# Two-slot scratch and completion waits in the ScalarE one-hot builder of a DLRM tower kernel

A Trainium2 kernel in raw Bass, reviewed for correctness before it was run.

## The reference

~~~python
import numpy as np
import jax
import jax.numpy as jnp
def _softmax(x, axis=-1):
    return jax.nn.softmax(x, axis=axis)
def _gelu(x):
    return jax.nn.gelu(x, approximate=True)
def _silu(x):
    return jax.nn.silu(x)
def _sigmoid(x):
    return jax.nn.sigmoid(x)
def _layernorm(x, axis=-1, eps=1e-05):
    m = jnp.mean(x, axis=axis, keepdims=True)
    v = jnp.var(x, axis=axis, keepdims=True)
    return (x - m) / jnp.sqrt(v + eps)
def _scatter_add(tgt, idx, src, axis=0):
    return tgt.at[idx].add(src)
def _segment_sum(src, seg, n):
    return jax.ops.segment_sum(src, seg, n)
kernel_name = 'mk_dlrm_tower_d1_rec_r8_cfe735'
def setup_inputs(seed: int=0):
    np.random.seed(seed)
    _w = jnp.asarray
    def _rec_inputs():
        import jax
        import jax.numpy as jnp
        _tk = jax.random.key(seed)
        dense_ctx = jax.random.normal(jax.random.fold_in(_tk, 190), (512, 16), jnp.float32)
        ids = jnp.stack([jax.random.randint(jax.random.fold_in(_tk, 200 + f), (512,), 0, v, jnp.int32) for f, v in enumerate([1250, 125000, 12500, 12500, 12500, 125000, 125000, 12500, 1000, 1250, 1250, 125000, 1250, 1000, 1000, 12500, 125000, 1250, 12500, 125000, 1000, 125000, 1250, 1250, 125000, 1250, 12500, 125000, 125000, 1250, 125000, 12500, 125000, 125000, 1250, 125000, 1000, 1000, 12500, 12500, 12500, 12500, 1000, 1250, 1000, 1250, 1000, 1250, 1000, 12500])], axis=1)
        tbl_0 = 0.05 * jax.random.normal(jax.random.fold_in(_tk, 500 + 0), (1250, 16), jnp.float32)
        tbl_1 = 0.05 * jax.random.normal(jax.random.fold_in(_tk, 500 + 1), (125000, 16), jnp.float32)
        tbl_2 = 0.05 * jax.random.normal(jax.random.fold_in(_tk, 500 + 2), (12500, 16), jnp.float32)
        tbl_3 = 0.05 * jax.random.normal(jax.random.fold_in(_tk, 500 + 3), (12500, 16), jnp.float32)
        tbl_4 = 0.05 * jax.random.normal(jax.random.fold_in(_tk, 500 + 4), (12500, 16), jnp.float32)
        tbl_5 = 0.05 * jax.random.normal(jax.random.fold_in(_tk, 500 + 5), (125000, 16), jnp.float32)
        tbl_6 = 0.05 * jax.random.normal(jax.random.fold_in(_tk, 500 + 6), (125000, 16), jnp.float32)
        tbl_7 = 0.05 * jax.random.normal(jax.random.fold_in(_tk, 500 + 7), (12500, 16), jnp.float32)
        tbl_8 = 0.05 * jax.random.normal(jax.random.fold_in(_tk, 500 + 8), (1000, 16), jnp.float32)
        tbl_9 = 0.05 * jax.random.normal(jax.random.fold_in(_tk, 500 + 9), (1250, 16), jnp.float32)
        tbl_10 = 0.05 * jax.random.normal(jax.random.fold_in(_tk, 500 + 10), (1250, 16), jnp.float32)
        tbl_11 = 0.05 * jax.random.normal(jax.random.fold_in(_tk, 500 + 11), (125000, 16), jnp.float32)
        tbl_12 = 0.05 * jax.random.normal(jax.random.fold_in(_tk, 500 + 12), (1250, 16), jnp.float32)
        tbl_13 = 0.05 * jax.random.normal(jax.random.fold_in(_tk, 500 + 13), (1000, 16), jnp.float32)
        tbl_14 = 0.05 * jax.random.normal(jax.random.fold_in(_tk, 500 + 14), (1000, 16), jnp.float32)
        tbl_15 = 0.05 * jax.random.normal(jax.random.fold_in(_tk, 500 + 15), (12500, 16), jnp.float32)
        tbl_16 = 0.05 * jax.random.normal(jax.random.fold_in(_tk, 500 + 16), (125000, 16), jnp.float32)
        tbl_17 = 0.05 * jax.random.normal(jax.random.fold_in(_tk, 500 + 17), (1250, 16), jnp.float32)
        tbl_18 = 0.05 * jax.random.normal(jax.random.fold_in(_tk, 500 + 18), (12500, 16), jnp.float32)
        tbl_19 = 0.05 * jax.random.normal(jax.random.fold_in(_tk, 500 + 19), (125000, 16), jnp.float32)
        tbl_20 = 0.05 * jax.random.normal(jax.random.fold_in(_tk, 500 + 20), (1000, 16), jnp.float32)
        tbl_21 = 0.05 * jax.random.normal(jax.random.fold_in(_tk, 500 + 21), (125000, 16), jnp.float32)
        tbl_22 = 0.05 * jax.random.normal(jax.random.fold_in(_tk, 500 + 22), (1250, 16), jnp.float32)
        tbl_23 = 0.05 * jax.random.normal(jax.random.fold_in(_tk, 500 + 23), (1250, 16), jnp.float32)
        tbl_24 = 0.05 * jax.random.normal(jax.random.fold_in(_tk, 500 + 24), (125000, 16), jnp.float32)
        tbl_25 = 0.05 * jax.random.normal(jax.random.fold_in(_tk, 500 + 25), (1250, 16), jnp.float32)
        tbl_26 = 0.05 * jax.random.normal(jax.random.fold_in(_tk, 500 + 26), (12500, 16), jnp.float32)
        tbl_27 = 0.05 * jax.random.normal(jax.random.fold_in(_tk, 500 + 27), (125000, 16), jnp.float32)
        tbl_28 = 0.05 * jax.random.normal(jax.random.fold_in(_tk, 500 + 28), (125000, 16), jnp.float32)
        tbl_29 = 0.05 * jax.random.normal(jax.random.fold_in(_tk, 500 + 29), (1250, 16), jnp.float32)
        tbl_30 = 0.05 * jax.random.normal(jax.random.fold_in(_tk, 500 + 30), (125000, 16), jnp.float32)
        tbl_31 = 0.05 * jax.random.normal(jax.random.fold_in(_tk, 500 + 31), (12500, 16), jnp.float32)
        tbl_32 = 0.05 * jax.random.normal(jax.random.fold_in(_tk, 500 + 32), (125000, 16), jnp.float32)
        tbl_33 = 0.05 * jax.random.normal(jax.random.fold_in(_tk, 500 + 33), (125000, 16), jnp.float32)
        tbl_34 = 0.05 * jax.random.normal(jax.random.fold_in(_tk, 500 + 34), (1250, 16), jnp.float32)
        tbl_35 = 0.05 * jax.random.normal(jax.random.fold_in(_tk, 500 + 35), (125000, 16), jnp.float32)
        tbl_36 = 0.05 * jax.random.normal(jax.random.fold_in(_tk, 500 + 36), (1000, 16), jnp.float32)
        tbl_37 = 0.05 * jax.random.normal(jax.random.fold_in(_tk, 500 + 37), (1000, 16), jnp.float32)
        tbl_38 = 0.05 * jax.random.normal(jax.random.fold_in(_tk, 500 + 38), (12500, 16), jnp.float32)
        tbl_39 = 0.05 * jax.random.normal(jax.random.fold_in(_tk, 500 + 39), (12500, 16), jnp.float32)
        tbl_40 = 0.05 * jax.random.normal(jax.random.fold_in(_tk, 500 + 40), (12500, 16), jnp.float32)
        tbl_41 = 0.05 * jax.random.normal(jax.random.fold_in(_tk, 500 + 41), (12500, 16), jnp.float32)
        tbl_42 = 0.05 * jax.random.normal(jax.random.fold_in(_tk, 500 + 42), (1000, 16), jnp.float32)
        tbl_43 = 0.05 * jax.random.normal(jax.random.fold_in(_tk, 500 + 43), (1250, 16), jnp.float32)
        tbl_44 = 0.05 * jax.random.normal(jax.random.fold_in(_tk, 500 + 44), (1000, 16), jnp.float32)
        tbl_45 = 0.05 * jax.random.normal(jax.random.fold_in(_tk, 500 + 45), (1250, 16), jnp.float32)
        tbl_46 = 0.05 * jax.random.normal(jax.random.fold_in(_tk, 500 + 46), (1000, 16), jnp.float32)
        tbl_47 = 0.05 * jax.random.normal(jax.random.fold_in(_tk, 500 + 47), (1250, 16), jnp.float32)
        tbl_48 = 0.05 * jax.random.normal(jax.random.fold_in(_tk, 500 + 48), (1000, 16), jnp.float32)
        tbl_49 = 0.05 * jax.random.normal(jax.random.fold_in(_tk, 500 + 49), (12500, 16), jnp.float32)
        _rk = jax.random.fold_in(_tk, 7)
        W_top1 = 0.0283866 * jax.random.normal(jax.random.fold_in(_tk, 801), (1241, 512), jnp.float32)
        W_top2 = 0.0441942 * jax.random.normal(jax.random.fold_in(_tk, 802), (512, 256), jnp.float32)
        W_top3 = 0.0625 * jax.random.normal(jax.random.fold_in(_tk, 803), (256, 1), jnp.float32)
        b_top1 = jnp.zeros((512,), jnp.float32)
        b_top2 = jnp.zeros((256,), jnp.float32)
        return (dense_ctx, ids, tbl_0, tbl_1, tbl_2, tbl_3, tbl_4, tbl_5, tbl_6, tbl_7, tbl_8, tbl_9, tbl_10, tbl_11, tbl_12, tbl_13, tbl_14, tbl_15, tbl_16, tbl_17, tbl_18, tbl_19, tbl_20, tbl_21, tbl_22, tbl_23, tbl_24, tbl_25, tbl_26, tbl_27, tbl_28, tbl_29, tbl_30, tbl_31, tbl_32, tbl_33, tbl_34, tbl_35, tbl_36, tbl_37, tbl_38, tbl_39, tbl_40, tbl_41, tbl_42, tbl_43, tbl_44, tbl_45, tbl_46, tbl_47, tbl_48, tbl_49, W_top1, b_top1, W_top2, b_top2, W_top3)
    dense_ctx, ids, tbl_0, tbl_1, tbl_2, tbl_3, tbl_4, tbl_5, tbl_6, tbl_7, tbl_8, tbl_9, tbl_10, tbl_11, tbl_12, tbl_13, tbl_14, tbl_15, tbl_16, tbl_17, tbl_18, tbl_19, tbl_20, tbl_21, tbl_22, tbl_23, tbl_24, tbl_25, tbl_26, tbl_27, tbl_28, tbl_29, tbl_30, tbl_31, tbl_32, tbl_33, tbl_34, tbl_35, tbl_36, tbl_37, tbl_38, tbl_39, tbl_40, tbl_41, tbl_42, tbl_43, tbl_44, tbl_45, tbl_46, tbl_47, tbl_48, tbl_49, W_top1, b_top1, W_top2, b_top2, W_top3 = _rec_inputs()
    def _L0_rec_setup():
        import jax, jax.numpy as jnp
        import numpy as np
        _NUM_FIELDS = 50
        _I_IDX, _J_IDX = np.triu_indices(_NUM_FIELDS, k=1)
        key = jax.random.key(seed)
        x = jax.random.normal(key, (2048, _NUM_FIELDS, 16), dtype=jnp.float32)
        return {'x': x}
    _L0_rec_all = _L0_rec_setup()
    _L0_rec_in = {k: v for k, v in _L0_rec_all.items() if k in ()}
    del _L0_rec_all
    return {'dense_ctx': dense_ctx, 'ids': ids, 'tbl_0': tbl_0, 'tbl_1': tbl_1, 'tbl_2': tbl_2, 'tbl_3': tbl_3, 'tbl_4': tbl_4, 'tbl_5': tbl_5, 'tbl_6': tbl_6, 'tbl_7': tbl_7, 'tbl_8': tbl_8, 'tbl_9': tbl_9, 'tbl_10': tbl_10, 'tbl_11': tbl_11, 'tbl_12': tbl_12, 'tbl_13': tbl_13, 'tbl_14': tbl_14, 'tbl_15': tbl_15, 'tbl_16': tbl_16, 'tbl_17': tbl_17, 'tbl_18': tbl_18, 'tbl_19': tbl_19, 'tbl_20': tbl_20, 'tbl_21': tbl_21, 'tbl_22': tbl_22, 'tbl_23': tbl_23, 'tbl_24': tbl_24, 'tbl_25': tbl_25, 'tbl_26': tbl_26, 'tbl_27': tbl_27, 'tbl_28': tbl_28, 'tbl_29': tbl_29, 'tbl_30': tbl_30, 'tbl_31': tbl_31, 'tbl_32': tbl_32, 'tbl_33': tbl_33, 'tbl_34': tbl_34, 'tbl_35': tbl_35, 'tbl_36': tbl_36, 'tbl_37': tbl_37, 'tbl_38': tbl_38, 'tbl_39': tbl_39, 'tbl_40': tbl_40, 'tbl_41': tbl_41, 'tbl_42': tbl_42, 'tbl_43': tbl_43, 'tbl_44': tbl_44, 'tbl_45': tbl_45, 'tbl_46': tbl_46, 'tbl_47': tbl_47, 'tbl_48': tbl_48, 'tbl_49': tbl_49, 'W_top1': W_top1, 'b_top1': b_top1, 'W_top2': W_top2, 'b_top2': b_top2, 'W_top3': W_top3}
def reference(dense_ctx, ids, tbl_0, tbl_1, tbl_2, tbl_3, tbl_4, tbl_5, tbl_6, tbl_7, tbl_8, tbl_9, tbl_10, tbl_11, tbl_12, tbl_13, tbl_14, tbl_15, tbl_16, tbl_17, tbl_18, tbl_19, tbl_20, tbl_21, tbl_22, tbl_23, tbl_24, tbl_25, tbl_26, tbl_27, tbl_28, tbl_29, tbl_30, tbl_31, tbl_32, tbl_33, tbl_34, tbl_35, tbl_36, tbl_37, tbl_38, tbl_39, tbl_40, tbl_41, tbl_42, tbl_43, tbl_44, tbl_45, tbl_46, tbl_47, tbl_48, tbl_49, W_top1, b_top1, W_top2, b_top2, W_top3):
    import jax
    import jax.numpy as jnp
    def _L0_rec_ref(x):
        import jax, jax.numpy as jnp
        import numpy as np
        _NUM_FIELDS = 50
        _I_IDX, _J_IDX = np.triu_indices(_NUM_FIELDS, k=1)
        gram = jnp.einsum('bid,bjd->bij', x, x)
        return gram[:, _I_IDX, _J_IDX]
    e = jnp.stack([tbl_0[ids[:, 0]], tbl_1[ids[:, 1]], tbl_2[ids[:, 2]], tbl_3[ids[:, 3]], tbl_4[ids[:, 4]], tbl_5[ids[:, 5]], tbl_6[ids[:, 6]], tbl_7[ids[:, 7]], tbl_8[ids[:, 8]], tbl_9[ids[:, 9]], tbl_10[ids[:, 10]], tbl_11[ids[:, 11]], tbl_12[ids[:, 12]], tbl_13[ids[:, 13]], tbl_14[ids[:, 14]], tbl_15[ids[:, 15]], tbl_16[ids[:, 16]], tbl_17[ids[:, 17]], tbl_18[ids[:, 18]], tbl_19[ids[:, 19]], tbl_20[ids[:, 20]], tbl_21[ids[:, 21]], tbl_22[ids[:, 22]], tbl_23[ids[:, 23]], tbl_24[ids[:, 24]], tbl_25[ids[:, 25]], tbl_26[ids[:, 26]], tbl_27[ids[:, 27]], tbl_28[ids[:, 28]], tbl_29[ids[:, 29]], tbl_30[ids[:, 30]], tbl_31[ids[:, 31]], tbl_32[ids[:, 32]], tbl_33[ids[:, 33]], tbl_34[ids[:, 34]], tbl_35[ids[:, 35]], tbl_36[ids[:, 36]], tbl_37[ids[:, 37]], tbl_38[ids[:, 38]], tbl_39[ids[:, 39]], tbl_40[ids[:, 40]], tbl_41[ids[:, 41]], tbl_42[ids[:, 42]], tbl_43[ids[:, 43]], tbl_44[ids[:, 44]], tbl_45[ids[:, 45]], tbl_46[ids[:, 46]], tbl_47[ids[:, 47]], tbl_48[ids[:, 48]], tbl_49[ids[:, 49]]], axis=1)
    z = _L0_rec_ref(e)
    z = z.reshape(z.shape[0], -1)
    h = jnp.concatenate([z, dense_ctx], axis=1)
    h = jnp.maximum(h @ W_top1 + b_top1, 0.0)
    h = jnp.maximum(h @ W_top2 + b_top2, 0.0)
    y = h @ W_top3
    return y
_drawn_inputs = setup_inputs
def setup_inputs(seed=0):
    import zlib
    import numpy as np
    out = dict(_drawn_inputs(seed))
    spreads = {'b_top1': (0.0, 0.1), 'b_top2': (0.0, 0.1)}
    factors = {'tbl_0': 5.194,
     'tbl_1': 5.133,
     'tbl_2': 4.317,
     'tbl_3': 4.329,
     'tbl_4': 4.764,
     'tbl_5': 4.834,
     'tbl_6': 4.26,
     'tbl_7': 4.505,
     'tbl_8': 4.934,
     'tbl_9': 4.732,
     'tbl_10': 4.399,
     'tbl_11': 4.782,
     'tbl_12': 4.333,
     'tbl_13': 4.519,
     'tbl_14': 4.888,
     'tbl_15': 4.597,
     'tbl_16': 4.927,
     'tbl_17': 4.387,
     'tbl_18': 4.62,
     'tbl_19': 4.872,
     'tbl_20': 4.442,
     'tbl_21': 4.658,
     'tbl_22': 4.802,
     'tbl_23': 4.651,
     'tbl_24': 4.275,
     'tbl_25': 4.503,
     'tbl_26': 4.425,
     'tbl_27': 4.958,
     'tbl_28': 4.51,
     'tbl_29': 5.003,
     'tbl_30': 5.211,
     'tbl_31': 5.676,
     'tbl_32': 4.678,
     'tbl_33': 4.458,
     'tbl_34': 5.459,
     'tbl_35': 4.473,
     'tbl_36': 4.781,
     'tbl_37': 4.456,
     'tbl_38': 4.57,
     'tbl_39': 4.355,
     'tbl_40': 4.688,
     'tbl_41': 4.655,
     'tbl_42': 4.658,
     'tbl_43': 4.423,
     'tbl_44': 4.31,
     'tbl_45': 4.79,
     'tbl_46': 4.552,
     'tbl_47': 4.17,
     'tbl_48': 4.658,
     'tbl_49': 4.716}
    for name, (base, spread) in spreads.items():
        noise = np.random.default_rng([zlib.crc32(name.encode()), seed]).standard_normal(out[name].shape)
        drawn = base * np.exp(spread * noise) if base else spread * noise
        out[name] = jnp.asarray(drawn.astype(out[name].dtype))
    for name, factor in factors.items():
        out[name] = (out[name] * factor).astype(out[name].dtype)
    return out
~~~

## The kernel before

This version failed with a data race:

~~~text
RaceCondition: Single-core race (core 0)
WRITE(apart) without proper synchronization with prior op READ(apart) which is Activation instruction #6, but this WRITE is only synchronized with Activation instructions through #5.
Prior Instruction I-1057 : ACT Activation wait:S[apart_ready]>=1 out=[dt.float32r@onehot_set:[[2048, 128], [1, 512]]] in=[dt.float32@apart_set:[[512, 128], [1, 512]], 1, -1, 0] func=ActivationFunctionType.Relu  update:S[even_ready]++1
Current Instruction I-1060 : ACT Activation out=[dt.float32@apart_set:[[512, 128], [1, 512]]] in=[dt.uint8@w1_set+1024:[[26624, 128], [1, 512]], dt.float32@const_set+201:[[205, 128], [1, 1]], 1, 0] func=ActivationFunctionType.Abs  update:S[apart_ready]++1
~~~

~~~python
import numpy as np
import concourse.bass as bass
from concourse import mybir
from contextlib import ExitStack
P = 128
FIELDS, DIM, BATCH = 50, 16, 512
GROUPS = P // DIM
LOWER = 5
LOCALS = BATCH // GROUPS
STEP = 4
STEPS = LOCALS // STEP
PER_STEP = STEP * GROUPS
GATHERED = 27
PICKED = FIELDS - GATHERED
LOW = 8
SHORT, LONG = 1000, 1250
SHORTS = 10
LONGS = PICKED - SHORTS
TABS = PICKED + LONGS
QUAD = 32
PER = 6
BATCHES = [range(g, min(g + PER, PICKED)) for g in range(0, PICKED, PER)]
LAST_ROWS = STEP * GATHERED
BLOCKS = -(-(STEPS - 1) * LAST_ROWS // P) + 1
BLOCK_OF = [-(-(k + 1) * LAST_ROWS // P) - 1 for k in range(STEPS - 1)] + [BLOCKS - 1]
AHEAD = 11
H1, H2 = 512, 256
MS = H1 // P
K1 = 13
SETS = {"A": (0, 13), "B": (13, 26), "C": (26, 39), "D": (39, 50)}
LEFT = list(range(0, 50)) + list(range(0, 13))
RIGHT = list(range(13, 50)) + list(range(26, 50))
RCOL = 64
BANDS = {"A": (0, LEFT[0:39]), "D": (39, LEFT[39:63]),
         "B": (RCOL, RIGHT[0:37]), "C": (RCOL + 37, RIGHT[37:61])}
NL, NR = len(LEFT), len(RIGHT)
COLS = 13
WL, WR = 24, 26
SPARE = 125
CHUNKS = [range(0, 4), range(4, 8), range(8, 11), range(11, 13), range(13, 14), range(14, 15), range(15, 16)]
TAB_PARTS = [slice(0, 9), slice(9, PICKED), slice(PICKED, TABS)]
def field_order(sizes):
    order = sorted(range(len(sizes)), key=lambda f: (-sizes[f], f))
    return order[:GATHERED] + sorted(order[GATHERED:], key=lambda f: (sizes[f], f))
def w1_rows(order):
    pair, n = {}, 0
    for i in range(FIELDS):
        for j in range(i + 1, FIELDS):
            pair[(i, j)] = n
            n += 1
    rows = np.full((P, K1), -1, np.int64)
    for name, (lo, hi) in SETS.items():
        first, members = BANDS[name]
        for c in range(hi - lo):
            for r, m in enumerate(members):
                a, b = order[m], order[lo + c]
                key = (min(a, b), max(a, b))
                if key in pair:
                    rows[first + r, c] = pair.pop(key)
    assert not pair
    for k in range(DIM + 1):
        rows[SPARE + k % 3, k // 3] = n + k
    return rows
C_ID, C_FOLD, C_MASK, C_Q, C_QB, C_H, C_ALL = 0, 128, 192, 200, 202, 204, 205
def constants():
    c = np.zeros((P, C_ALL), np.float32)
    p = np.arange(P)
    c[:, C_ID:C_ID + P] = np.eye(P)
    for odd in range(2):
        c[p, C_FOLD + QUAD * odd + DIM * odd + p % DIM] = 1
    c[p, C_MASK + p // DIM] = 1
    c[:, C_Q], c[:, C_Q + 1] = p, -p
    c[:, C_QB], c[:, C_QB + 1] = P + p % QUAD, -(P + p % QUAD)
    c[:, C_H] = p // DIM
    return c
def build(nc, table, idx, offs, picked_ids, tabs_in, const_in, rest_in, zrow_in, corner_in, w1_in, w2_in, b2_in,
          w3_in, scratch, out):
    fp32, f32r = mybir.dt.float32, mybir.dt.float32r
    i32, u8 = mybir.dt.int32, mybir.dt.uint8
    ALU, ACT, AX = mybir.AluOpType, mybir.ActivationFunctionType, mybir.AxisListType
    with ExitStack() as ctx:
        def sb(name, shape, dt=fp32):
            return ctx.enter_context(nc.sbuf_tensor(name, shape, dt))
        def ps(name, shape):
            return ctx.enter_context(nc.psum_tensor(name, shape, fp32))
        def sem(name):
            return ctx.enter_context(nc.semaphore(name))
        ids = sb("ids", [P, BLOCKS * GROUPS], i32)
        off = sb("off", [P, BLOCKS * GROUPS], i32)
        rows = sb("rows", [P, BLOCKS * GROUPS], i32)
        emb = sb("emb", [P, BLOCKS, GROUPS * DIM])
        const = sb("const", [P, C_ALL])
        NF = PICKED * BATCH // P
        pid = sb("pid", [P, NF], i32)
        qh32 = sb("qh32", [P, 2, NF], i32)
        qh8 = sb("qh8", [P, 2, NF], u8)
        QB = -(-LONGS // 4)
        qb = sb("qb", [P, QB, BATCH], u8)
        w1 = sb("w1", [P, K1, H1])
        qh = w1[:, :, :].rearrange("p k n -> p (k n)").bitcast(u8)[:, 0:2 * PICKED * BATCH]
        qh = qh.rearrange("p (a f b) -> p a f b", a=2, b=BATCH)
        hi = sb("hi", [P, TABS, P], f32r)
        lo = sb("lo", [P, TABS, P], f32r)
        NOH, NMK = 4, 2 * PER
        onehot = sb("onehot", [P, NOH, BATCH], f32r)
        onehot_b = sb("onehot_b", [P, 2, BATCH], f32r)
        apart = sb("apart", [P, BATCH])
        masked = sb("masked", [P, NMK, BATCH])
        flat = sb("flat", [P, (BLOCKS - 1) * P])
        xt = sb("xt", [P, STEPS, STEP, P])
        NBD = 2
        bd = sb("bd", [P, NBD, GROUPS, STEP, FIELDS])
        z = sb("z", [P, K1, BATCH])
        w2 = sb("w2", [P, MS, H2])
        b2 = sb("b2", [P, H2])
        w3 = sb("w3", [P, H2])
        h1 = sb("h1", [P, H1])
        h1s = sb("h1s", [P, MS, 64])
        h1t = sb("h1t", [P, MS, P])
        h2 = sb("h2", [P, H2])
        h2w = sb("h2w", [P, H2])
        y = sb("y", [P, len(CHUNKS)])
        tabs = z[:, :, :].rearrange("p k b -> p (k b)")[:, 0:TABS * P].rearrange("p (g x) -> p g x", x=P)
        tr = ps("tr", [P, 2, 256])
        gram = ps("gram", [P, 2, STEP, 256])
        h1p = ps("h1p", [P, H1])
        h1tp = ps("h1tp", [P, MS, P])
        h2p = ps("h2p", [P, 512])
        pick = gram[:, :, :, :].rearrange("p a b n -> p (a b n)").rearrange("p (s n) -> p s n", n=BATCH)
        sums = [h1p[:, :], h1tp[:, :, :].rearrange("p m b -> p (m b)"), h2p[:, :], h1p[:, :]]
        ids_here, rows_ready = sem("ids_here"), sem("rows_ready")
        const_here, pid_here = sem("const_here"), sem("pid_here")
        tabs_here = [sem(f"tabs_here{i}") for i in range(3)]
        split, qh_ready, scratch_ready = sem("split"), sem("qh_ready"), sem("scratch_ready")
        qh_here = [sem(f"qh_here{i}") for i in range(len(BATCHES))]
        qb_here = sem("qb_here")
        hi_ready, lo_ready = sem("hi_ready"), sem("lo_ready")
        even_ready, odd_ready, onehot_b_ready = sem("even_ready"), sem("odd_ready"), sem("onehot_b_ready")
        apart_ready = sem("apart_ready")
        picked, masked_ready = sem("picked"), sem("masked_ready")
        summed, small_ready = sem("summed"), sem("small_ready")
        rest_here, w1_here, w2_here = sem("rest_here"), sem("w1_here"), sem("w2_here")
        gathered = [sem(f"gathered{j}") for j in range(BLOCKS)]
        turned, flat_ready, xt_ready = sem("turned"), sem("flat_ready"), sem("xt_ready")
        bd_low, bd_high, h1_added = sem("bd_low"), sem("bd_high"), sem("h1_added")
        gram_ready, z_d, z_c, z_a, z_b = [sem(n) for n in ("gram_ready", "z_d", "z_c", "z_a", "z_b")]
        h1_ready, h1_copied, h1_turned, h1t_ready = sem("h1_ready"), sem("h1_copied"), sem("h1_turned"), sem("h1t_ready")
        h2_ready, h2_biased, y_ready, stored = sem("h2_ready"), sem("h2_biased"), sem("y_ready"), sem("stored")
        block = ctx.enter_context(nc.Block())
        def samples(c):
            return len(CHUNKS[c]) * PER_STEP
        def gram_at(first, n, k, width, at, cols):
            v = gram[first:first + n, k % 2, :, 0:GROUPS * width]
            return v.rearrange("p b (o j) -> p b o j", j=width)[:, :, :, at:at + cols]
        def z_at(first, n, k, cols):
            v = z[first:first + n, 0:cols, k * PER_STEP:(k + 1) * PER_STEP]
            return v.rearrange("p c (b o) -> p b o c", o=GROUPS)
        @block.gpsimd
        def _(pool):
            pool.wait_ge(rows_ready, 1)
            for k in range(BLOCKS):
                for o in range(GROUPS):
                    n = k * GROUPS + o
                    pool.indirect_dma_start(
                        out=emb[:, k, o * DIM:(o + 1) * DIM], out_offset=None, in_=table[:, :],
                        in_offset=bass.IndirectOffsetOnAxis(ap=rows[:, n:n + 1], axis=0)).then_inc(gathered[k], 16)
        @block.sync
        def _(sp):
            sp.dma_start(ids[:, :], idx).then_inc(ids_here, 16)
            sp.dma_start(off[:, :], offs).then_inc(ids_here, 16)
            sp.wait_ge(qh_ready, 1)
            sp.dma_start(scratch.rearrange("a (p x) -> p a x", p=P), qh8[:, :, :]).then_inc(scratch_ready, 16)
            sp.wait_ge(scratch_ready, 16)
            fields = scratch.rearrange("a (f b) -> a f b", b=BATCH)
            for i, f in enumerate(BATCHES):
                f = slice(f[0], f[-1] + 1)
                sp.dma_start(qh[:, :, f, :], fields[:, f, :].partition_broadcast(P)).then_inc(qh_here[i], 16)
                if i < 2:
                    sp.dma_start(tabs[:, TAB_PARTS[i + 1], :], tabs_in[:, TAB_PARTS[i + 1], :]).then_inc(tabs_here[i + 1], 16)
                if i == 0:
                    for j in range(P // QUAD):
                        own = fields[0, SHORTS + j:PICKED:4, :]
                        sp.dma_start(qb[QUAD * j:QUAD * (j + 1), 0:own.shape[0], :],
                                     own.partition_broadcast(QUAD)).then_inc(qb_here, 16)
            sp.wait_ge(lo_ready, 3)
            sp.dma_start(z[SPARE:P, :, :], rest_in).then_inc(rest_here, 16)
            sp.dma_start(z[NL:NL + 1, :, :], zrow_in).then_inc(rest_here, 16)
            sp.dma_start(z[39:NL, 11:13, :], corner_in).then_inc(rest_here, 16)
            sp.dma_start(w2[:, :, :], w2_in).then_inc(w2_here, 16)
            sp.dma_start(b2[:, :], b2_in.partition_broadcast(P)).then_inc(w2_here, 16)
            sp.dma_start(w3[:, :], w3_in.partition_broadcast(P)).then_inc(w2_here, 16)
            sp.wait_ge(masked_ready, PICKED)
            for part in (slice(0, 4), slice(4, 8), slice(8, K1)):
                sp.dma_start(w1[:, part, :], w1_in[:, part, :]).then_inc(w1_here, 16)
            for c, steps in enumerate(CHUNKS):
                sp.wait_ge(y_ready, c + 1)
                at = steps[0] * PER_STEP
                sp.dma_start(out[at:at + samples(c), :], y[0:samples(c), c:c + 1]).then_inc(stored, 16)
            sp.wait_ge(stored, 16 * len(CHUNKS))
        @block.tensor
        def _(pe):
            def pick_rows(g):
                pe.wait_ge(odd_ready if g % 2 else even_ready, g // 2 + 1)
                pe.wait_ge(lo_ready, 1 if g < 9 else 2 if g < SHORTS else 3)
                if g >= 4:
                    pe.wait_ge(masked_ready, g - 3)
                terms = [(hi, g, onehot[:, g % NOH, :]), (lo, g, onehot[:, g % NOH, :])]
                if g >= SHORTS:
                    b = g - SHORTS
                    pe.wait_ge(onehot_b_ready, b // 4 + 1)
                    terms += [(hi, PICKED + b, onehot_b[:, b // 4 % 2, :]), (lo, PICKED + b, onehot_b[:, b // 4 % 2, :])]
                for i, (part, at, moving) in enumerate(terms):
                    mm = nc.tensor.matmul(pick[:, g % 4, :], part[:, at, :], moving,
                                          start=i == 0, stop=i == len(terms) - 1)
                mm.then_inc(picked, 1)
            def add_up(t):
                n = len(BATCHES[t])
                pe.wait_ge(masked_ready, BATCHES[t][-1] + 1)
                if t == 3:
                    pe.wait_ge(small_ready, 1)
                first = t % 2 * PER
                for odd in range(2):
                    for j in range(GROUPS // 2):
                        o = 2 * j + odd
                        mm = nc.tensor.matmul(
                            sums[t][QUAD * j:QUAD * (j + 1), 0:n * LOCALS],
                            const[:, C_FOLD + QUAD * odd:C_FOLD + QUAD * (odd + 1)],
                            masked[:, first:first + n, o * LOCALS:(o + 1) * LOCALS], start=odd == 0, stop=odd == 1)
                mm.then_inc(summed, 1)
            def top1(c, blocks):
                n = samples(c)
                at = CHUNKS[c][0] * PER_STEP
                if blocks[0] == 0:
                    pe.wait_ge(z_a, CHUNKS[c][-1] + 1)
                    pe.wait_ge(z_b, CHUNKS[c][-1] + 1)
                    if c:
                        pe.wait_ge(h1_copied, c)
                    else:
                        pe.wait_ge(w1_here, 48)
                        pe.wait_ge(rest_here, 48)
                ways = P // n
                for k in blocks:
                    w = k % ways
                    mm = nc.tensor.matmul(h1p[n * w:n * (w + 1), :], z[:, k, at:at + n], w1[:, k, :],
                                          start=k < ways, stop=k + ways >= K1)
                if blocks[-1] == K1 - 1:
                    mm.then_inc(h1_ready, 1)
            def turn(c):
                pe.wait_ge(h1_copied, c + 1)
                if c:
                    pe.wait_ge(h1t_ready, c)
                for m in range(MS):
                    mm = nc.tensor.transpose(h1tp[:, m, :], h1[:, m * P:(m + 1) * P], const[:, C_ID:C_ID + P])
                mm.then_inc(h1_turned, 1)
            def top2(c):
                n = samples(c)
                if c == 0:
                    pe.wait_ge(w2_here, 48)
                else:
                    pe.wait_ge(h2_biased, c)
                pe.wait_ge(h1t_ready, c + 1)
                for m in range(MS):
                    mm = nc.tensor.matmul(h2p[0:n, 0:H2], h1t[:, m, 0:n], w2[:, m, :], start=m == 0, stop=m == MS - 1)
                mm.then_inc(h2_ready, 1)
            def turn_step(k):
                j = BLOCK_OF[k]
                if k and j == BLOCK_OF[k - 1]:
                    return
                pe.wait_ge(gathered[j], 16 * GROUPS)
                if j >= 2:
                    pe.wait_ge(flat_ready, j - 1)
                nc.tensor.transpose(tr[:, j % 2, 0:P], emb[:, j, :], const[:, C_ID:C_ID + P]).then_inc(turned, 1)
            def multiply(k):
                pe.wait_ge(bd_low, k + 1)
                pe.wait_ge(bd_high, k + 1)
                if k >= 2:
                    pe.wait_ge(z_a, k - 1)
                    pe.wait_ge(z_b, k - 1)
                for b in range(STEP):
                    nc.tensor.matmul(gram[0:NL, k % 2, b, 0:GROUPS * WL], xt[:, k, b, 0:NL],
                                     bd[:, k % NBD, :, b, FIELDS - WL:FIELDS], start=True, stop=True)
                    mm = nc.tensor.matmul(gram[RCOL:RCOL + NR, k % 2, b, 0:GROUPS * WR], xt[:, k, b, RCOL:RCOL + NR],
                                          bd[:, k % NBD, :, b, 0:WR], start=True, stop=True)
                mm.then_inc(gram_ready, 1)
            pe.wait_ge(const_here, 16)
            for g in range(PICKED):
                pick_rows(g)
                if g % PER == 1 and g > PER:
                    add_up(g // PER - 1)
            add_up(len(BATCHES) - 1)
            middle = {7: [(turn, 0)], 11: [(turn, 1)], 13: [(turn, 2), (top1, 3, range(K1))],
                      14: [(top1, 4, range(K1))], 15: [(top1, 5, range(K1))]}
            after = {4: [(top1, 0, range(0, 5))], 5: [(top1, 0, range(5, 9))], 6: [(top1, 0, range(9, K1))],
                     7: [(top2, 0)],
                     8: [(top1, 1, range(0, 5))], 9: [(top1, 1, range(5, 9))], 10: [(top1, 1, range(9, K1))],
                     11: [(top2, 1), (top1, 2, range(0, 5))], 12: [(top1, 2, range(5, K1))],
                     13: [(top2, 2), (turn, 3), (top2, 3)], 14: [(turn, 4), (top2, 4)],
                     15: [(turn, 5), (top1, 6, range(K1)), (top2, 5), (turn, 6), (top2, 6)]}
            turn_step(0)
            for k in range(STEPS):
                if k > AHEAD:
                    turn_step(k)
                elif k < AHEAD:
                    turn_step(k + 1)
                for stage, *what in middle.get(k, []):
                    stage(*what)
                multiply(k)
                for stage, *what in after.get(k, []):
                    stage(*what)
        @block.scalar
        def _(act):
            act.dma_start(pid[:, :], picked_ids).then_inc(pid_here, 16)
            act.dma_start(const[:, :], const_in).then_inc(const_here, 16)
            act.dma_start(tabs[:, TAB_PARTS[0], :], tabs_in[:, TAB_PARTS[0], :]).then_inc(tabs_here[0], 16)
            def tables(i):
                act.wait_ge(tabs_here[i], 16)
                nc.scalar.copy(hi[:, TAB_PARTS[i], :], tabs[:, TAB_PARTS[i], :]).then_inc(hi_ready, 1)
            made = [0]
            def one_hot(dst, q, minus, ready):
                n = dst.shape[0]
                nc.scalar.activation(apart[0:n, :], q, ACT.Abs, bias=const[0:n, minus:minus + 1]).then_inc(apart_ready, 1)
                made[0] += 1
                act.wait_ge(apart_ready, made[0])
                nc.scalar.activation(dst, apart[0:n, :], ACT.Relu, bias=1.0, scale=-1.0).then_inc(ready, 1)
            def place_sums(t):
                act.wait_ge(summed, t + 1)
                n, at = len(BATCHES[t]), BATCHES[t][0]
                src = sums[t][:, 0:n * LOCALS].rearrange("p (f b) -> p b f", b=LOCALS)
                for to in (GATHERED, RCOL + GATHERED - 13, RCOL + 37 + GATHERED - 26):
                    dst = xt[:, :, :, to + at:to + at + n].rearrange("p k b f -> p (k b) f")
                    cp = nc.scalar.copy(dst, src)
                cp.then_inc(small_ready, 1)
            tables(0)
            act.wait_ge(const_here, 16)
            for g in range(0, PICKED, 2):
                if g % PER == 0:
                    act.wait_ge(qh_here[g // PER], 16)
                if g in (2, 4):
                    tables(g // 2)
                if g >= SHORTS and (g - SHORTS) % 4 == 0:
                    b = (g - SHORTS) // 4
                    if b == 0:
                        act.wait_ge(qb_here, 64)
                    if b >= 2:
                        act.wait_ge(picked, SHORTS + 4 * (b - 1))
                    n = QUAD * min(4, LONGS - 4 * b)
                    one_hot(onehot_b[0:n, b % 2, :], qb[0:n, b, :], C_QB + 1, onehot_b_ready)
                if g >= NOH:
                    act.wait_ge(picked, g - NOH + 1)
                one_hot(onehot[:, g % NOH, :], qh[:, 0, g, :], C_Q + 1, even_ready)
                if g % PER == 4 and g > PER:
                    place_sums(g // PER - 1)
            for t in range(len(BATCHES)):
                if PER * (t + 1) + 4 >= PICKED:
                    place_sums(t)
            def lay_out(k):
                j = BLOCK_OF[k]
                new = k == 0 or j > BLOCK_OF[k - 1]
                if new:
                    act.wait_ge(turned, j + 1)
                if j < BLOCKS - 1:
                    if new:
                        nc.scalar.copy(flat[:, j * P:(j + 1) * P], tr[:, j % 2, 0:P]).then_inc(flat_ready, 1)
                    act.wait_ge(flat_ready, j + 1)
                    src = flat[:, k * LAST_ROWS:(k + 1) * LAST_ROWS]
                else:
                    src = tr[:, j % 2, 0:LAST_ROWS]
                src = src.rearrange("p (b f) -> p b f", f=GATHERED)
                for at, n, to in ((0, GATHERED, 0), (0, 13, 50), (13, GATHERED - 13, RCOL), (26, GATHERED - 26, RCOL + 37)):
                    cp = nc.scalar.copy(xt[:, k, :, to:to + n], src[:, :, at:at + n])
                cp.then_inc(xt_ready, 1)
                if k >= NBD:
                    act.wait_ge(gram_ready, k - NBD + 1)
                act.wait_ge(xt_ready, k + 1)
                for o in range(LOWER, GROUPS):
                    cp = nc.scalar.mul(bd[:, k % NBD, o, :, :], xt[:, k, :, COLS:COLS + FIELDS],
                                       const[:, C_MASK + o:C_MASK + o + 1])
                cp.then_inc(bd_high, 1)
            def copy_h1(c):
                act.wait_ge(h1_ready, c + 1)
                if c:
                    act.wait_ge(h1_turned, c)
                nc.scalar.copy(h1[:, :], h1p[:, :]).then_inc(h1_copied, 1)
            middle = {13: 3, 14: 4, 15: 5}
            after = {6: 0, 10: 1, 12: 2, 15: 6}
            lay_out(0)
            for k in range(STEPS):
                if k > AHEAD:
                    lay_out(k)
                elif k < AHEAD:
                    lay_out(k + 1)
                if k in middle:
                    copy_h1(middle[k])
                act.wait_ge(gram_ready, k + 1)
                nc.scalar.copy(z_at(96, RCOL + NR - 96, k, COLS),
                               gram_at(96, RCOL + NR - 96, k, WR, COLS, COLS)).then_inc(z_c, 1)
                act.wait_ge(z_d, k + 1)
                nc.scalar.copy(z_at(0, 39, k, COLS), gram_at(0, 39, k, WL, 11, COLS)).then_inc(z_a, 1)
                if k in after:
                    copy_h1(after[k])
        @block.vector
        def _(dve):
            dve.wait_ge(ids_here, 32)
            nc.vector.tensor_tensor(rows[:, :], ids[:, :], off[:, :], ALU.add).then_inc(rows_ready, 1)
            dve.wait_ge(pid_here, 16)
            nc.vector.tensor_scalar(qh32[:, 0, :], pid[:, :], 3, None, ALU.logical_shift_right).then_inc(split, 1)
            nc.vector.tensor_scalar(qh32[:, 1, :], pid[:, :], LOW - 1, None, ALU.bitwise_and).then_inc(split, 1)
            dve.wait_ge(split, 2)
            nc.vector.tensor_copy(qh8[:, :, :], qh32[:, :, :]).then_inc(qh_ready, 1)
            def rest_of_tables(i):
                dve.wait_ge(hi_ready, i + 1)
                nc.vector.tensor_tensor(lo[:, TAB_PARTS[i], :], tabs[:, TAB_PARTS[i], :],
                                        hi[:, TAB_PARTS[i], :].bitcast(fp32), ALU.subtract).then_inc(lo_ready, 1)
            rest_of_tables(0)
            dve.wait_ge(const_here, 16)
            def mask(g):
                dve.wait_ge(picked, g + 1)
                if g >= NMK:
                    dve.wait_ge(summed, g // PER - 1)
                nc.vector.scalar_tensor_tensor(out=masked[:, g % NMK, :], in0=qh[:, 1, g, :],
                                               scalar=const[:, C_H:C_H + 1], in1=pick[:, g % 4, :],
                                               op0=ALU.is_equal, op1=ALU.mult).then_inc(masked_ready, 1)
            for g in range(PICKED):
                if g % PER == 0:
                    dve.wait_ge(qh_here[g // PER], 16)
                if g % 2:
                    if g >= NOH:
                        dve.wait_ge(picked, g - NOH + 1)
                    nc.vector.tensor_scalar(onehot[:, g % NOH, :], qh[:, 0, g, :], const[:, C_Q:C_Q + 1], None,
                                            ALU.is_equal).then_inc(odd_ready, 1)
                if g >= 2:
                    mask(g - 2)
                if g in (3, 5):
                    rest_of_tables(g // 2)
            mask(PICKED - 2)
            mask(PICKED - 1)
            dve.wait_ge(small_ready, len(BATCHES))
            def spread(k):
                dve.wait_ge(xt_ready, k + 1)
                if k >= NBD:
                    dve.wait_ge(gram_ready, k - NBD + 1)
                shape = [P, LOWER, STEP, FIELDS]
                cols = xt[:, k, :, COLS:COLS + FIELDS].unsqueeze(1).to_broadcast(shape)
                own = const[:, C_MASK:C_MASK + LOWER].unsqueeze(2).unsqueeze(3).to_broadcast(shape)
                nc.vector.tensor_tensor(bd[:, k % NBD, 0:LOWER], cols, own, ALU.mult).then_inc(bd_low, 1)
            added = [0]
            def relu_h1(c):
                n = samples(c)
                dve.wait_ge(h1_turned, c + 1)
                if c:
                    dve.wait_ge(h2_ready, c)
                src = h1tp[:, :, 0:n]
                if n <= P // 2:
                    parts = h1tp[:, :, :].rearrange("p m (w n) -> p m n w", n=n)
                    src = h1s[:, :, 0:n]
                    nc.vector.tensor_reduce(src, parts, AX.X, ALU.add).then_inc(h1_added, 1)
                    added[0] += 1
                    dve.wait_ge(h1_added, added[0])
                nc.vector.tensor_scalar(h1t[:, :, 0:n], src, 0.0, None, ALU.max).then_inc(h1t_ready, 1)
            def last(c):
                n = samples(c)
                dve.wait_ge(h2_ready, c + 1)
                if c == 0:
                    dve.wait_ge(w2_here, 48)
                else:
                    dve.wait_ge(y_ready, c)
                nc.vector.tensor_tensor(h2[0:n, :], h2p[0:n, 0:H2], b2[0:n, :], ALU.add).then_inc(h2_biased, 1)
                dve.wait_ge(h2_biased, c + 1)
                nc.vector.scalar_tensor_tensor(out=h2w[0:n, :], in0=h2[0:n, :], scalar=0.0, in1=w3[0:n, :],
                                               op0=ALU.max, op1=ALU.mult, accum_out=y[0:n, c:c + 1]).then_inc(y_ready, 1)
            middle = {7: [(relu_h1, 0)], 8: [(last, 0)], 11: [(relu_h1, 1)], 12: [(last, 1)], 13: [(relu_h1, 2)],
                      14: [(last, 2), (last, 3)], 15: [(last, 4)]}
            after = {13: [(relu_h1, 3)], 14: [(relu_h1, 4)], 15: [(relu_h1, 5), (last, 5), (relu_h1, 6), (last, 6)]}
            spread(0)
            for k in range(STEPS):
                if k > AHEAD:
                    spread(k)
                elif k < AHEAD:
                    spread(k + 1)
                for stage, c in middle.get(k, []):
                    stage(c)
                dve.wait_ge(gram_ready, k + 1)
                nc.vector.tensor_copy(z_at(QUAD, NL - QUAD, k, 11), gram_at(QUAD, NL - QUAD, k, WL, 0, 11)).then_inc(z_d, 1)
                dve.wait_ge(z_c, k + 1)
                nc.vector.tensor_copy(z_at(RCOL, 37, k, COLS), gram_at(RCOL, 37, k, WR, 0, COLS)).then_inc(z_b, 1)
                for stage, c in after.get(k, []):
                    stage(c)
def kernel(**inputs):
    import concourse.bacc as bacc
    from concourse.bass_utils import run_bass_kernel_spmd as run
    nc = bacc.Bacc("TRN2", target_bir_lowering=False, num_devices=1)
    tables = [np.asarray(inputs[f"tbl_{f}"]) for f in range(FIELDS)]
    sizes = [t.shape[0] for t in tables]
    order = field_order(sizes)
    assert [sizes[f] for f in order[GATHERED:]] == [SHORT] * SHORTS + [LONG] * LONGS
    ids = np.asarray(inputs["ids"])
    mine = ids.reshape(LOCALS, GROUPS, FIELDS)[..., order[:GATHERED]].transpose(0, 2, 1).reshape(-1, GROUPS)
    starts = np.cumsum([0] + [sizes[f] for f in order[:GATHERED - 1]]).astype(np.int32)
    begin = np.tile(starts, LOCALS)
    idx = np.zeros((BLOCKS * P, GROUPS), np.int32)
    offs = np.zeros((BLOCKS * P, GROUPS), np.int32)
    for at, rows in ((0, slice(0, -LAST_ROWS)), ((BLOCKS - 1) * P, slice(-LAST_ROWS, None))):
        n = len(begin[rows])
        idx[at:at + n] = mine[rows]
        offs[at:at + n] = begin[rows, None]
    idx, offs = (np.ascontiguousarray(a.reshape(BLOCKS, P, GROUPS).transpose(1, 0, 2)).reshape(P, -1) for a in (idx, offs))
    picked_ids = np.ascontiguousarray(
        ids.reshape(LOCALS, GROUPS, FIELDS)[..., order[GATHERED:]].transpose(2, 1, 0)).reshape(P, -1)
    tabs = np.zeros((P, TABS, LOW * DIM), np.float32)
    for g, f in enumerate(order[GATHERED:]):
        wide = np.zeros((2 * P * LOW, DIM), np.float32)
        wide[:sizes[f]] = tables[f]
        wide = wide.reshape(2, P, LOW * DIM)
        tabs[:, g] = wide[0]
        if g >= SHORTS:
            b = g - SHORTS
            tabs[QUAD * (b % 4):QUAD * (b % 4 + 1), PICKED + b] = wide[1, :QUAD]
    dense = np.asarray(inputs["dense_ctx"])
    rest = np.zeros((3, K1, BATCH), np.float32)
    for k in range(DIM):
        rest[k % 3, k // 3] = dense[:, k]
    rest[DIM % 3, DIM // 3] = 1.0
    w = np.concatenate([np.asarray(inputs["W_top1"]), np.asarray(inputs["b_top1"])[None], np.zeros((1, H1), np.float32)])
    arrays = {
        "table": np.concatenate([tables[f] for f in order[:GATHERED]], axis=0),
        "idx": idx,
        "offs": offs,
        "picked_ids": picked_ids,
        "tabs": tabs,
        "const": constants(),
        "rest": rest,
        "zrow": np.zeros((1, K1, BATCH), np.float32),
        "corner": np.zeros((NL - 39, 2, BATCH), np.float32),
        "w1": np.ascontiguousarray(w[w1_rows(order)]),
        "w2": np.ascontiguousarray(np.asarray(inputs["W_top2"]).reshape(MS, P, H2).transpose(1, 0, 2)),
        "b2": np.asarray(inputs["b_top2"]),
        "w3": np.ascontiguousarray(np.asarray(inputs["W_top3"]).reshape(-1)),
    }
    aps = [nc.dram_tensor("in_" + n, a.shape, mybir.dt.from_np(a.dtype), kind="ExternalInput").ap()
           for n, a in arrays.items()]
    scratch = nc.dram_tensor("scratch", (2, PICKED * BATCH), mybir.dt.uint8, kind="Internal").ap()
    out = nc.dram_tensor("out", (BATCH, 1), mybir.dt.float32, kind="ExternalOutput").ap()
    build(nc, *aps, scratch, out)
    r = run(nc, [{"in_" + n: a for n, a in arrays.items()}], core_ids=[0])
    return r.results[0]["out"]
~~~

## The change

The one-hot builder on ScalarE makes each row set in two steps, Abs into `apart` and then Relu into the one-hot buffer. The change gives `apart` two slots that alternate by call. Before a slot is written again, the builder waits for the Relu that read it two calls earlier. The list `made` records which semaphore and which count each Relu raises, because calls alternate between `even_ready` and `onehot_b_ready`. This should order the reuse that the race detector reported and still let neighbouring calls overlap.

~~~diff
--- before.py
+++ after.py
@@ -103,9 +103,9 @@
         lo = sb("lo", [P, TABS, P], f32r)
         NOH, NMK = 4, 2 * PER
         onehot = sb("onehot", [P, NOH, BATCH], f32r)
         onehot_b = sb("onehot_b", [P, 2, BATCH], f32r)
-        apart = sb("apart", [P, BATCH])
+        apart = sb("apart", [P, 2, BATCH])
         masked = sb("masked", [P, NMK, BATCH])
         flat = sb("flat", [P, (BLOCKS - 1) * P])
         xt = sb("xt", [P, STEPS, STEP, P])
         NBD = 2
@@ -314,15 +314,17 @@
             act.dma_start(tabs[:, TAB_PARTS[0], :], tabs_in[:, TAB_PARTS[0], :]).then_inc(tabs_here[0], 16)
             def tables(i):
                 act.wait_ge(tabs_here[i], 16)
                 nc.scalar.copy(hi[:, TAB_PARTS[i], :], tabs[:, TAB_PARTS[i], :]).then_inc(hi_ready, 1)
-            made = [0]
+            made = []
             def one_hot(dst, q, minus, ready):
-                n = dst.shape[0]
-                nc.scalar.activation(apart[0:n, :], q, ACT.Abs, bias=const[0:n, minus:minus + 1]).then_inc(apart_ready, 1)
-                made[0] += 1
-                act.wait_ge(apart_ready, made[0])
-                nc.scalar.activation(dst, apart[0:n, :], ACT.Relu, bias=1.0, scale=-1.0).then_inc(ready, 1)
+                n, i = dst.shape[0], len(made)
+                if i >= 2:
+                    act.wait_ge(*made[i - 2])
+                nc.scalar.activation(apart[0:n, i % 2, :], q, ACT.Abs, bias=const[0:n, minus:minus + 1]).then_inc(apart_ready, 1)
+                act.wait_ge(apart_ready, i + 1)
+                nc.scalar.activation(dst, apart[0:n, i % 2, :], ACT.Relu, bias=1.0, scale=-1.0).then_inc(ready, 1)
+                made.append((ready, 1 + sum(m[0] is ready for m in made)))
             def place_sums(t):
                 act.wait_ge(summed, t + 1)
                 n, at = len(BATCHES[t]), BATCHES[t][0]
                 src = sums[t][:, 0:n * LOCALS].rearrange("p (f b) -> p b f", b=LOCALS)
~~~

## The check

The check is the build for the chip, then a run in the instruction-level simulator with its race detector on. The run must end, and the outputs must be finite and agree with the reference within bounds. The ways it can end:

A. it passes
B. a data race: two accesses to the same memory (SBUF, PSUM or DRAM) that nothing orders, a PSUM bank conflict among them
C. a semaphore race: a wait that different increments can meet, or an increment or clear that is not ordered with a wait and can change what the wait sees
D. deadlock or hang: instructions wait on each other for ever, whether the build finds the cycle, the simulator stops, or the run times out
E. NaN or inf turns up in an output or on the way
F. wrong values: finite, but they differ from the reference by more than the check allows
G. a read of memory that was never written or still holds another tile's data, or an access out of bounds
H. the build refuses the kernel: no space, an operand or instruction that the hardware rules do not allow, or a check of the builder such as low-precision accumulation
I. the chip stops the program with an error

## The review, before the run

**The changed code.** There are 16 `one_hot` calls: twelve even fields and four `onehot_b` blocks, at g = 10, 14, 18 and 22. Call i writes `apart[0:n, i % 2, :]` after `act.wait_ge(*made[i - 2])`. The recorded count `1 + sum(m[0] is ready ...)` is taken before the append, so it is the right ordinal: calls 5 and 6 give (onehot_b_ready, 1) and (even_ready, 6). Abs to Relu is ordered by `apart_ready >= i + 1`. The reported write after read is closed, and both semaphores are raised only by ScalarE.

**Space.** The tensors add up to about 209,300 bytes per partition, 2,048 more than before. The Trainium skill's SBUF page leaves about 208 KiB (212,992 bytes) usable, so it fits. PSUM is exactly eight banks.

**Pick phase, found safe.**
- One-hot slots are freed by `picked >= g - 3`. `onehot_b` is freed by `picked >= 14` and `picked >= 18`.
- `pick` slots are freed by `masked_ready >= g - 3`, and `masked` slots by `summed`.
- `sums[3]` reuses `h1p` after `small_ready >= 1`.
- `tabs` aliases `z`, and the DMAs into `z` wait for `lo_ready >= 3`. `qh` aliases `w1`, whose loads wait for `masked_ready >= 23`; that reaches ScalarE's reads through `picked` and `even_ready`.
- The last `onehot_b` block writes 32 partitions. The older rows below it meet zero table rows.

**Gram phase, found safe.** `gram`, `bd`, `flat` and `h1` reuse is ordered. The overlapping `z` rows are ordered by `z_d` and `z_c`. The column bands of `xt` cover every column read.

**Less certain.** Both halves of `tr` lie in one bank. TensorE may write one half while ScalarE reads the other. The Trainium skill's PSUM page calls that a collision by bank and quadrant, so a strict detector could object.

**Least trusted: the hand-written stage order near step 13.** `AHEAD = 11`, so from k = 12 each engine prepares step k inside iteration k rather than one iteration ahead. `BLOCK_OF[13] = 11` and `BLOCK_OF[14] = 12`, so step 14 needs a new transposed block.

- TensorE at k = 13 runs `turn_step(13)` (`turned` = 12), `turn(2)`, `top1(3)` and `multiply(13)`, then `after[13] = [(top2, 2), (turn, 3), (top2, 3)]`. `top2(3)` executes `pe.wait_ge(h2_biased, c)` with c = 3.
- `h2_biased` is raised only in `last`. `last(0)` and `last(1)` have run, so it stands at 2. The third increment comes from `last(2)`, which VectorE has in `middle[14]`.
- VectorE at k = 14 first runs `spread(14)`, because `k > AHEAD`. It waits for `xt_ready >= 15`. Calls `lay_out(0)` to `lay_out(13)` have raised it to 14.
- ScalarE at k = 14 first runs `lay_out(14)`. A new block makes it execute `act.wait_ge(turned, j + 1)`, which is `turned >= 13`.
- The thirteenth transpose is in `turn_step(14)`, in TensorE's iteration 14, behind the blocked `top2(3)`.

The cycle is TensorE on `h2_biased`, VectorE on `xt_ready`, ScalarE on `turned`, and back to TensorE. No other instruction raises these semaphores. Each engine's waits stand in program order, so timing cannot break the cycle.

The waits just before it are met. `top2(2)` needs `h2_biased >= 2` and `h1t_ready >= 3`. `turn(3)` needs `h1_copied >= 4`, which ScalarE supplies in its `middle[13]`. `relu_h1(3)` then raises `h1t_ready` to 4, so `h2_biased` is the one wait left. `top2(1)` and `top2(4)` to `top2(6)` close no such cycle. SP is left waiting for `y_ready >= 3`.

The change does not touch this schedule. The earlier run stopped at the second one-hot, so that run never reached it. Only an earlier detector complaint, most likely over `tr`, would come first.

Chances: A 5%, B 11%, C 1%, D 77%, E 1%, F 2%, G 1%, H 1%, I 1%.

Forecast: D.

## The result

The version failed with a data race.

~~~text
PsumBankConflict: PSUM bank conflict (core 0): Activation READ(tr) and the earlier PE WRITE(tr) both use PSUM bank 0, partitions 0-31, and nothing orders them: the earlier instruction is PE instruction #106 and engine Activation is only synchronized with PE instructions through #105. Two engines may not access one 2048-byte PSUM bank within the same 32-partition quadrant at the same time, reads included and whether or not their bytes overlap (here partitions 0-127 on PE and 0-127 on Activation): the bank is one single-ported RAM per partition and the hardware does not arbitrate. On trn2 the NEFF runs to completion and NRT reports TRAINIUM_NC_ERROR_TYPE_PSUM_COLLISION (NRT_EXEC_COMPLETED_WITH_ERR, code 1004), a colliding read can return corrupted data and a colliding Activation or DVE write is mostly dropped; measured for every pairing of a PE write, an Activation read or write and a DVE read or write in one block, clean across quadrants and across banks. Order the two with a semaphore wait, or put them on different banks. (neuron-cc's scheduler fences such pairs, in a pass concourse does not run; Tile serializes the accesses to each PSUM bank.)
Prior Instruction I-625 :  PE Matmult wait:S[gathered1]>=128 out=[dt.float32@tr_set+256:[[512, 128], [1, 128]]] in=[dt.float32@const_set:[[205, 128], [1, 128]], dt.float32@emb_set+128:[[1792, 128], [1, 128]]] start_tensor_calc=True stop_tensor_calc=True is_transpose=True tile_size=(128, 128) tile_position=(0, 0)  update:S[turned]++1
Current Instruction I-1154 : ACT TensorCopy wait:S[turned]>=1 out=[dt.float32@flat_set:[[1664, 128], [1, 128]]] in=[dt.float32@tr_set:[[512, 128], [1, 128]]]  update:S[flat_ready]++1
~~~

## The repair

A later version passed the same check. Against the failing version:

~~~diff
--- before.py
+++ after.py
@@ -121,7 +121,7 @@
         h2w = sb("h2w", [P, H2])
         y = sb("y", [P, len(CHUNKS)])
         tabs = z[:, :, :].rearrange("p k b -> p (k b)")[:, 0:TABS * P].rearrange("p (g x) -> p g x", x=P)
-        tr = ps("tr", [P, 2, 256])
+        tr = ps("tr", [P, P])
         gram = ps("gram", [P, 2, STEP, 256])
         h1p = ps("h1p", [P, H1])
         h1tp = ps("h1tp", [P, MS, P])
@@ -267,9 +267,9 @@
                 if k and j == BLOCK_OF[k - 1]:
                     return
                 pe.wait_ge(gathered[j], 16 * GROUPS)
-                if j >= 2:
-                    pe.wait_ge(flat_ready, j - 1)
-                nc.tensor.transpose(tr[:, j % 2, 0:P], emb[:, j, :], const[:, C_ID:C_ID + P]).then_inc(turned, 1)
+                if j:
+                    pe.wait_ge(flat_ready, j)
+                nc.tensor.transpose(tr[:, :], emb[:, j, :], const[:, C_ID:C_ID + P]).then_inc(turned, 1)
             def multiply(k):
                 pe.wait_ge(bd_low, k + 1)
                 pe.wait_ge(bd_high, k + 1)
@@ -362,11 +362,11 @@
                     act.wait_ge(turned, j + 1)
                 if j < BLOCKS - 1:
                     if new:
-                        nc.scalar.copy(flat[:, j * P:(j + 1) * P], tr[:, j % 2, 0:P]).then_inc(flat_ready, 1)
+                        nc.scalar.copy(flat[:, j * P:(j + 1) * P], tr[:, :]).then_inc(flat_ready, 1)
                     act.wait_ge(flat_ready, j + 1)
                     src = flat[:, k * LAST_ROWS:(k + 1) * LAST_ROWS]
                 else:
-                    src = tr[:, j % 2, 0:LAST_ROWS]
+                    src = tr[:, 0:LAST_ROWS]
                 src = src.rearrange("p (b f) -> p b f", f=GATHERED)
                 for at, n, to in ((0, GATHERED, 0), (0, 13, 50), (13, GATHERED - 13, RCOL), (26, GATHERED - 26, RCOL + 37)):
                     cp = nc.scalar.copy(xt[:, k, :, to:to + n], src[:, :, at:at + n])
@@ -471,8 +471,8 @@
                 nc.vector.scalar_tensor_tensor(out=h2w[0:n, :], in0=h2[0:n, :], scalar=0.0, in1=w3[0:n, :],
                                                op0=ALU.max, op1=ALU.mult, accum_out=y[0:n, c:c + 1]).then_inc(y_ready, 1)
             middle = {7: [(relu_h1, 0)], 8: [(last, 0)], 11: [(relu_h1, 1)], 12: [(last, 1)], 13: [(relu_h1, 2)],
-                      14: [(last, 2), (last, 3)], 15: [(last, 4)]}
-            after = {13: [(relu_h1, 3)], 14: [(relu_h1, 4)], 15: [(relu_h1, 5), (last, 5), (relu_h1, 6), (last, 6)]}
+                      14: [(last, 3)], 15: [(last, 4)]}
+            after = {13: [(relu_h1, 3), (last, 2)], 14: [(relu_h1, 4)], 15: [(relu_h1, 5), (last, 5), (relu_h1, 6), (last, 6)]}
             spread(0)
             for k in range(STEPS):
                 if k > AHEAD:
~~~

## Which parts matter

Each of these was run through the same check:

- only the part of the repair at lines 124 to 124 (from `tr = ps("tr", [P, 2, 256])`) of the failing version: was refused by the build ("IndexError: too many indices for AP: access pattern is 2-dimensional, but 3 were indexed /   line 545, in kernel: build(nc, *aps, scratch, out) /   line 200, in build: @block.tensor")
- only the part of the repair at lines 270 to 272 (from `if j >= 2:`) of the failing version: was refused by the build ("AssertionError: matmul output free dimension mismatch: expected 128 (rhs free dimension), but got 512 /   line 545, in kernel: build(nc, *aps, scratch, out) /   line 200, in build: @block.tensor")
- only the part of the repair at lines 365 to 365 (from `nc.scalar.copy(flat[:, j * P:(j + 1) * P], tr[:, j % 2, 0:P]).then_inc`) of the failing version: was refused by the build ("AssertionError: tensor_copy free size mismatch: AP[0] has 128 elements per partition, AP[1] has 512 elements per partition /   line 545, in kernel: build(nc, *aps, scratch, out) /   line 310, in build: @block.scalar")
- only the part of the repair at lines 369 to 369 (from `src = tr[:, j % 2, 0:LAST_ROWS]`) of the failing version: was refused by the build ("IndexError: slice (Some(0), Some(108), None) for dimension 1 is out of range [0, 2] for [128, 2, 256] /   line 545, in kernel: build(nc, *aps, scratch, out) /   line 310, in build: @block.scalar")
- the repair without its part at lines 124 to 124 (from `tr = ps("tr", [P, 2, 256])`) of the failing version: was refused by the build ("AssertionError: matmul output free dimension mismatch: expected 128 (rhs free dimension), but got 512 /   line 545, in kernel: build(nc, *aps, scratch, out) /   line 200, in build: @block.tensor")
- the repair without its part at lines 270 to 272 (from `if j >= 2:`) of the failing version: was refused by the build ("IndexError: too many indices for AP: access pattern is 2-dimensional, but 3 were indexed /   line 545, in kernel: build(nc, *aps, scratch, out) /   line 200, in build: @block.tensor")

## Why

`tr = ps("tr", [P, 2, 256])` holds 2 × 256 × 4 = 2,048 bytes per partition, exactly one PSUM bank. Its two halves alternate by `j % 2` as if they were separate buffers. That separates the bytes, but not the bank.

TensorE's wait is `if j >= 2: pe.wait_ge(flat_ready, j - 1)`. It orders transpose j after the copy of block j-2, the last user of the same half. That wait does not order transpose j against the copy of block j-1, which reads the other half of the same bank; for several j, 1 among them, nothing else does either. For j = 1 there is no `flat_ready` wait at all.

The instruction numbers fit:

- `pick_rows` issues 10 × 2 + 13 × 4 = 72 matmuls, and the four `add_up` calls issue 4 × 8 = 32. That makes 104.
- `turn_step(0)` is then PE instruction #105 and writes half 0.
- In trip k = 0, `turn_step(k + 1)` runs for step 1. `BLOCK_OF[1]` is ceil(216/128) - 1 = 1, so this is a new block and #106. It writes `tr_set+256` after waiting only for `gathered1`.
- ScalarE's `lay_out(0)` waits for `turned` >= 1, which #105 meets, and copies half 0 into `flat`. It is synchronized through #105 only.

Transpose #106 and that copy therefore use bank 0, partitions 0-127, with no order between them. The pattern is not confined to the start: transpose 2 waits for `flat_ready` >= 1 and may meet the copy of block 1.

The repair makes `tr` a single `[P, P]` tile and has transpose j wait for `flat_ready` >= j whenever j is nonzero. Transpose j now starts only after block j-1 has been copied out, and copy j already waits for `turned` >= j + 1. The accesses to `tr` take strict turns. The last block, j = 13, waits for 13 copies, and blocks 0 to 12 supply exactly 13. No later transpose into `tr` follows its direct reads. This is a real ordering, so it cures the conflict.

The stricter wait is what does the work. The new shape and the three changed index expressions only reduce `tr` to one slot. Every partial run shown was refused by the build, because the declaration and the indexing disagreed, so those runs do not separate the two. Keeping the two halves and changing only the wait should also cure the conflict (not run). Two halves in different banks would separate them too, but the PSUM tensors of this version already fill exactly eight banks, so a second bank for `tr` does not fit without other changes (not run).

The last hunk moves `(last, 2)` from VectorE's `middle[14]` to `after[13]`. It has nothing to do with the reported conflict. It does remove a cycle that can be read from the code:

- TensorE, trip 13: `top2(3)` waits for `h2_biased` >= 3, and stands before `turn_step(14)` of trip 14.
- VectorE, trip 14: `spread(14)` waits for `xt_ready` >= 15, and stands before `last(2)`, which gives the third `h2_biased`.
- ScalarE, trip 14: `lay_out(14)` waits for `turned` >= 13 before it raises `xt_ready` to 15. `turn_step(14)` gives that count, behind the blocked `top2(3)`.

In the repaired order `last(2)` comes in trip 13, before `spread(14)`. The failing run stopped at the bank conflict and never reached this point. The repair without this hunk was not run, so the deadlock rests on the code alone.

The changed `apart` code held, and the change did not touch `tr`: the conflict was already in the version before it. The reported ScalarE instruction comes after every `one_hot` call in program order, and no complaint about `apart` came first.

## On a chip

Yes, if the two accesses overlap in time, which nothing prevents. The Trainium skill's PSUM page reports that a TensorE write and a ScalarE read on one bank and quadrant raise `PSUM_COLLISION` (status 1004) even at disjoint columns, and that colliding reads mostly return wrong data; the tool message gives the same status and says that a colliding read can return corrupted data. How often the two would meet in this kernel on a chip is not shown.

## The review in hindsight

The review named the cause and chose another letter. It wrote "TensorE may write one half while ScalarE reads the other", cited the bank-and-quadrant rule, and then left it at "a strict detector could object" with 11% on B.

It never followed the first two `turn_step` calls. `if j >= 2` gives transpose 1 no `flat_ready` wait, and the copy in `lay_out(0)` waits only for `turned` >= 1, so the pair is unordered in trip 0. That both halves of `tr` lie in one bank, the other half of the fault, the review had right.

The deadlock at step 13 is sound as a reading of the code, and the repair changes that schedule. But the question was what fails first, and trip 0 comes long before trip 13. The review's own sentence "Only an earlier detector complaint, most likely over `tr`, would come first" held the answer. Its reading of the `apart` change was right.

## What to carry to other kernels

When a PSUM tile is split into alternating slots, compute the bytes per slot against the 2,048-byte bank. If two slots share a bank and quadrant, check that each engine's accesses there are ordered against every other engine's, the previous slot's reader included and not only the reader of the same slot. Trace the first two trips, where a guard such as `j >= 2` skips the wait. When several faults are visible, order them by where execution reaches them before naming the first failure.
